# A change to a kernel

A Trainium2 kernel in Tile for eight cores. Each change is traced through the code before it is run; then its result is given, and at the end why.

## The inputs

From the reference program:

~~~python
kernel_name = 'mk_adj_resnorm_d2_adj_r2_fa58e3'
~~~

The reference program's inputs, by name, type and shape, before any split over the cores:

~~~text
x: bfloat16 [128, 128, 128]
adj: bfloat16 [128, 128]
L0_gnn_Wg0: bfloat16 [128, 128]
L0_gnn_bg0: bfloat16 [128]
L0_gnn_Wg1: bfloat16 [128, 128]
L0_gnn_bg1: bfloat16 [128]
L0_gnn_Wih: bfloat16 [4, 512, 128]
L0_gnn_Whh: bfloat16 [4, 512, 128]
L0_gnn_bih: bfloat16 [4, 512]
L0_gnn_bhh: bfloat16 [4, 512]
L1_gnn_W1: bfloat16 [256, 128]
L1_gnn_b1: bfloat16 [256]
L1_gnn_g1: bfloat16 [256]
L1_gnn_be1: bfloat16 [256]
L1_gnn_W2: bfloat16 [128, 256]
L1_gnn_b2: bfloat16 [128]
L1_gnn_g2: bfloat16 [128]
L1_gnn_be2: bfloat16 [128]
~~~

## The kernel

This version passes the check below.

~~~python
import contextlib
import math
import concourse.bass as bass
from concourse import mybir
from concourse.libnrt import (
    PhysicalAddress,
    get_dma_mask_from_physical,
    logical_to_physical_core_id,
)
from concourse.masks import make_identity
BF = mybir.dt.bfloat16
F32 = mybir.dt.float32
I32 = mybir.dt.int32
ALU = mybir.AluOpType
ACTF = mybir.ActivationFunctionType
ENG = mybir.EngineType
AX = mybir.AxisListType
NB = 16
T = 128
D = 128
NROW = NB * T
NTOT = 8 * NROW
EPS = 1e-5
CHUNK = (2, 3, 0, 1)
GW = 256
SKEW = 1
NOP = "nop"
PRE = "pre"
LAG = 2
def input_shard_spec():
    return {"x": (("core_a", "core_b", "hbm"), None, None)}
def _phys(logical, arm):
    return logical_to_physical_core_id(logical, arm.node_id_4, trn_type="TRN2")
def kernel(tc, ins, outs):
    nc = tc.nc
    out = outs[0]
    V, S, P, G = nc.vector, nc.scalar, nc.tensor, nc.gpsimd
    with tc.sbuf_pool(name="const", bufs=1) as cp, tc.sbuf_pool(
        name="work", bufs=4
    ) as wp:
        pools = {}
        stack = contextlib.ExitStack()
        def ptile(nm):
            return pools["a"].tile([128, 2, 512], F32, name=nm, tag="L")
        def btile(nm):
            return pools["b"].tile([128, 512], F32, name=nm, tag="B")
        def mtile(nm):
            return pools["b"].tile([128, 512], F32, name=nm, tag="M", bufs=2)
        adj = cp.tile([128, 128], BF, name="adj")
        xs = [cp.tile([128, 4, D], BF, name=f"xs{k}") for k in range(4)]
        wg = cp.tile([128, 2, 128], BF, name="wg")
        bg = cp.tile([128, 2, 128], BF, name="bg")
        wih = [cp.tile([128, 4, 128], BF, name=f"wih{p}") for p in range(4)]
        whh = [None] + [cp.tile([128, 4, 128], BF, name=f"whh{p}") for p in range(1, 4)]
        bias = cp.tile([128, 4, 4, 128], BF, name="bias")
        w1 = cp.tile([128, 2, 128], BF, name="w1")
        w2 = cp.tile([128, 2, 128], BF, name="w2")
        gb = cp.tile([1, 6, 128], BF, name="gb")
        ones = cp.tile([128, 512], BF, name="ones")
        idf = cp.tile([128, 128], F32, name="idf")
        idb = cp.tile([128, 128], BF, name="idb")
        epsc = cp.tile([128, 1], F32, name="epsc")
        mhalf = cp.tile([128, 4], F32, name="mhalf")
        warm = cp.tile([128, 1], F32, name="warm")
        x_t = ins["x"].rearrange("b t d -> t b d")
        def wload(dst, nm, p):
            nc.sync.dma_start(out=dst[p][:], in_=ins[nm][p, :, :].rearrange("(q j) h -> q j h", j=4))
        nc.sync.dma_start(out=adj[:], in_=ins["adj"][:, :])
        nc.scalar.dma_start(out=xs[0][:], in_=x_t[:, 0:4, :])
        nc.sync.dma_start(out=wg[:, 0, :], in_=ins["L0_gnn_Wg0"][:, :])
        nc.scalar.dma_start(out=xs[1][:], in_=x_t[:, 4:8, :])
        make_identity(nc, idf[:])
        V.memset(epsc[:], EPS)
        V.memset(mhalf[:], -0.5)
        V.memset(bg[:], 0.0)
        V.memset(ones[:], 1.0)
        S.activation(warm[:], epsc[:], ACTF.Sigmoid)
        nc.sync.dma_start(out=bg[0:1, 0, :], in_=ins["L0_gnn_bg0"][:].unsqueeze(0))
        nc.sync.dma_start(out=wg[:, 1, :], in_=ins["L0_gnn_Wg1"][:, :])
        nc.sync.dma_start(out=bg[0:1, 1, :], in_=ins["L0_gnn_bg1"][:].unsqueeze(0))
        wload(wih, "L0_gnn_Wih", 0)
        nc.sync.dma_start(out=xs[2][:], in_=x_t[:, 8:12, :])
        G.memset(bias[:], 0.0)
        for r, nm in ((0, "L0_gnn_bih"), (1, "L0_gnn_bhh")):
            nc.sync.dma_start(
                out=bias[r : r + 1, :, :, :].rearrange("o p g h -> o (p g h)"),
                in_=ins[nm][:, :].flatten().unsqueeze(0),
            )
        nc.sync.dma_start(out=xs[3][:], in_=x_t[:, 12:16, :])
        for p in (1, 2, 3):
            wload(wih, "L0_gnn_Wih", p)
            wload(whh, "L0_gnn_Whh", p)
        nc.sync.dma_start(out=w1[:], in_=ins["L1_gnn_W1"].rearrange("(k p) d -> p k d", p=128))
        nc.sync.dma_start(out=w2[:], in_=ins["L1_gnn_W2"].rearrange("o (k h) -> o k h", k=2))
        nc.sync.dma_start(out=gb[:, 0:2, :], in_=ins["L1_gnn_g1"].rearrange("(o k h) -> o k h", o=1, k=2))
        nc.sync.dma_start(out=gb[:, 2:4, :], in_=ins["L1_gnn_be1"].rearrange("(o k h) -> o k h", o=1, k=2))
        nc.sync.dma_start(out=gb[:, 4, :], in_=ins["L1_gnn_g2"][:].unsqueeze(0))
        nc.sync.dma_start(out=gb[:, 5, :], in_=ins["L1_gnn_be2"][:].unsqueeze(0))
        cen = cp.tile([128, 128], BF, name="cen")
        cen4 = cp.tile([128, 4, 128], BF, name="cen4")
        sel1 = cp.tile([32, 4], F32, name="sel1")
        sel2 = cp.tile([16, 2], F32, name="sel2")
        V.tensor_copy(idb[:], idf[:])
        V.tensor_scalar(cen[:], idf[:], -1.0 / 128, None, ALU.add)
        recv1 = cp.tile([32, 128], F32, name="recv1")
        recv2 = cp.tile([16, 128], F32, name="recv2")
        recv = cp.tile([128, 4, 7, 512], BF, name="recv")
        with tc.collective(
            replica_groups=[list(range(8))],
            shared_outs=[recv1[:], recv2[:], recv[:]],
            sems=6,
        ) as cc:
            pools["a"] = stack.enter_context(tc.psum_pool(name="psa", bufs=4))
            p0 = ptile("p0")
            adjT_ps = p0[:, 0, :].bitcast(BF)[:, 0:128]
            P.transpose(adjT_ps, adj[:], idb[:])
            adjT = cp.tile([128, 128], BF, name="adjT")
            V.tensor_copy(adjT[:], adjT_ps)
            P.matmul(p0[:, 1, 0:128], lhsT=ones[:, 0:128], rhs=adjT[:], start=True, stop=True)
            rsum = cp.tile([128, 128], BF, name="rsum")
            V.tensor_copy(rsum[:], p0[:, 1, 0:128])
            wihT = [cp.tile([128, 4, 128], BF, name=f"wihT{p}") for p in range(4)]
            whhT = [None] + [cp.tile([128, 4, 128], BF, name=f"whhT{p}") for p in range(1, 4)]
            gbias = cp.tile([128, 4], F32, name="gbias")
            w1T = cp.tile([128, 2, 128], BF, name="w1T")
            w2T = cp.tile([128, 2, 128], BF, name="w2T")
            def wtrans(ps, bank, dst, src):
                V.tensor_scalar(src[64:96], src[64:96], 2.0, None, ALU.mult)
                pv = ps[:, bank, :].bitcast(BF)
                for j in range(4):
                    P.transpose(pv[:, j * 128 : (j + 1) * 128], src[:, j, :], idb[:])
                pw = pv[:, 0:512].rearrange("h (j g m) -> h g m j", j=4, g=4)
                dw = dst[:].rearrange("h s (m j) -> h s m j", j=4)
                return (dw, pw)
            def wcopy(dw, pw):
                V.tensor_copy(dw[:, 0:2], pw[:, 2:4])
                V.tensor_copy(dw[:, 2:4], pw[:, 0:2])
            hT = [cp.tile([128, 4, T], BF, name=f"hT{k}") for k in range(4)]
            xc = [cp.tile([128, 4, D], BF, name=f"xc{k}") for k in range(4)]
            x1 = [cp.tile([128, 4, D], BF, name=f"x1_{k}") for k in range(4)]
            z = [cp.tile([128, 2, 512], BF, name=f"z{k}") for k in range(4)]
            bst1 = cp.tile([128, 2, 4, 6], F32, name="bst1")
            ahT = cp.tile([128, 128], BF, name="ahT")
            aff = cp.tile([128, 6], F32, name="aff")
            rsq = 1.0 / math.sqrt(128.0)
            def lstm_step(st, k, p, j, bs):
                nb = len(bs)
                nw = T // p
                N = nb * nw
                win = hT[k][:, bs[0] : bs[0] + nb, 0 : nw * p].rearrange("h b (i p) -> h b i p", p=p)
                src = win[:, :, :, j]
                ns = 3 if j == 0 else 4
                if j == 0:
                    yield PRE
                ps = ptile("pl").rearrange("p a b -> p (a b)")
                def gate(s):
                    return ps[:, s * GW : s * GW + N]
                for s in range(ns):
                    P.matmul(gate(s), lhsT=wihT[p - 1][:, s, :], rhs=src, start=(s % 2 == 0), stop=False)
                    if j == 0 or s > 0:
                        P.matmul(
                            gate(s), lhsT=bias[:, p - 1, CHUNK[s], :], rhs=ones[:, 0:N],
                            start=False, stop=(j == 0 and s in (1, 2)),
                        )
                if j > 0:
                    yield PRE
                    for s in range(4):
                        P.matmul(
                            gate(s), lhsT=whhT[p - 1][:, s, :], rhs=st["h"][:, 0:N], start=False, stop=(s % 2 == 1)
                        )
                gt = wp.tile([128, 4, GW], BF, name="gt", bufs=6)
                pv = ps.rearrange("p (s n) -> p s n", s=4)
                if j == 0:
                    S.activation(gt[:, 0:3, 0:N], pv[:, 0:3, 0:N], ACTF.Sigmoid)
                else:
                    S.activation(gt[:, 0, 0:N], pv[:, 0, 0:N], ACTF.Tanh, bias=gbias[:, p - 1 : p], scale=0.5)
                    S.activation(gt[:, 1:4, 0:N], pv[:, 1:4, 0:N], ACTF.Sigmoid)
                def finish():
                    c = wp.tile([128, GW], BF, name="c", bufs=8)
                    t2 = wp.tile([128, GW], BF, name="t2")
                    if j == 0:
                        V.tensor_scalar(t2[:, 0:N], gt[:, 0, 0:N], 2.0, -1.0, ALU.mult, ALU.add)
                        V.tensor_tensor(c[:, 0:N], t2[:, 0:N], gt[:, 2, 0:N], ALU.mult)
                    else:
                        t1 = wp.tile([128, GW], BF, name="t1")
                        V.tensor_tensor(t2[:, 0:N], gt[:, 0, 0:N], gt[:, 2, 0:N], ALU.mult)
                        V.tensor_tensor(t1[:, 0:N], gt[:, 3, 0:N], st["c"][:, 0:N], ALU.mult)
                        V.tensor_tensor(c[:, 0:N], t1[:, 0:N], t2[:, 0:N], ALU.add)
                    th = wp.tile([128, GW], BF, name="th")
                    S.activation(th[:, 0:N], c[:, 0:N], ACTF.Tanh)
                    if j == p - 1:
                        V.tensor_tensor(
                            src, gt[:, 1, 0:N].rearrange("p (b i) -> p b i", b=nb),
                            th[:, 0:N].rearrange("p (b i) -> p b i", b=nb), ALU.mult,
                        )
                    else:
                        h = wp.tile([128, GW], BF, name="h", bufs=8)
                        V.tensor_tensor(h[:, 0:N], gt[:, 1, 0:N], th[:, 0:N], ALU.mult)
                        st["h"] = h
                    st["c"] = c
                yield finish
            def stream(k):
                fb = [128, 4, 128]
                hv = hT[k][:].rearrange("p b t -> p (b t)")
                ps = ptile("pf")
                for i in range(4):
                    P.matmul(ps[:, 0, i * 128 : (i + 1) * 128], lhsT=xs[k][:, i, :], rhs=adjT[:], start=True, stop=True)
                uT = wp.tile([128, 512], BF, name="uT")
                yield lambda: V.tensor_copy(uT[:], ps[:, 0, :])
                ps2 = ptile("pf2")
                P.matmul(ps2[:, 0, :], lhsT=bg[:, 0, :], rhs=rsum[:].unsqueeze(1).to_broadcast(fb), start=True, stop=False)
                P.matmul(ps2[:, 0, :], lhsT=wg[:, 0, :], rhs=uT[:], start=False, stop=True)
                h0 = wp.tile([128, 512], BF, name="h0")
                yield lambda: S.activation(h0[:], ps2[:, 0, :], ACTF.Relu)
                ps3 = ptile("pf3")
                P.matmul(ps3[:, 0, :], lhsT=ones[:, 0:128], rhs=bg[:, 1, :].unsqueeze(1).to_broadcast(fb), start=True, stop=False)
                for i in range(4):
                    sl = slice(i * 128, (i + 1) * 128)
                    P.matmul(ps3[:, 0, sl], lhsT=h0[:, sl], rhs=wg[:, 1, :], start=False, stop=(i == 3))
                vv = wp.tile([128, 512], BF, name="vv")
                yield lambda: V.tensor_copy(vv[:], ps3[:, 0, :])
                ps4 = ptile("pf4")
                for i in range(4):
                    sl = slice(i * 128, (i + 1) * 128)
                    P.matmul(ps4[:, 0, sl], lhsT=vv[:, sl], rhs=adjT[:], start=True, stop=True)
                def fin():
                    S.activation(hv, ps4[:, 0, :], ACTF.Relu)
                    xm = wp.tile([128, 4], F32, name="xm")
                    V.tensor_reduce(xm[:], xs[k][:], AX.X, ALU.add)
                    G.tensor_scalar(xm[:], xm[:], 1.0 / 128, None, ALU.mult)
                    G.tensor_tensor(xc[k][:], xs[k][:], xm[:].unsqueeze(2).to_broadcast([128, 4, D]), ALU.subtract)
                yield fin
                for h in range(2):
                    yield from lstm_step({}, k, 1, 0, (2 * h, 2 * h + 1))
                for p in (2, 3, 4):
                    st = {}
                    for j in range(p):
                        yield from lstm_step(st, k, p, j, (0, 1, 2, 3))
                py = ptile("py")
                P.matmul(py[:, 0, :], lhsT=idb[:], rhs=xc[k][:], start=True, stop=False)
                for i in range(4):
                    P.matmul(py[:, 0, i * 128 : (i + 1) * 128], lhsT=hT[k][:, i, :], rhs=cen[:], start=False, stop=(i == 3))
                ms = wp.tile([128, 4], F32, name="ms")
                rms = wp.tile([128, 4], F32, name="rms")
                def sumsq():
                    for i in range(4):
                        jk = wp.tile([128, 128], BF, name="jk")
                        S.activation(jk[:], py[:, 0, i * 128 : (i + 1) * 128], ACTF.Square, scale=rsq, accum_out=ms[:, i : i + 1])
                    G.tensor_scalar(ms[:], ms[:], EPS, None, ALU.add)
                    G.tensor_tensor(rms[:], ms[:], mhalf[:], ALU.pow)
                yield sumsq
                if k < 3:
                    yield NOP
                V.tensor_tensor(
                    x1[k][:], py[:, 0, :].rearrange("p (b d) -> p b d", b=4),
                    rms[:].unsqueeze(2).to_broadcast(fb), ALU.mult,
                )
                pa = ptile("pa")
                for i in range(4):
                    P.matmul(pa[:, 0, i * 128 : (i + 1) * 128], lhsT=x1[k][:, i, :], rhs=ahT[:], start=True, stop=True)
                ag = wp.tile([128, 512], BF, name="ag")
                yield lambda: S.activation(ag[:], pa[:, 0, :], ACTF.Copy)
                pz = ptile("pz")
                for q in range(2):
                    P.matmul(pz[:, q, :], lhsT=w1T[:, q, :], rhs=ag[:], start=True, stop=True)
                def zout():
                    for q in range(2):
                        V.bn_stats(bst1[:, q, k, :], pz[:, q, :])
                    S.activation(z[k][:], pz[:], ACTF.Copy)
                yield zout
            def weights():
                V.tensor_scalar(bias[0:2, :, 2, :], bias[0:2, :, 2, :], 2.0, None, ALU.mult)
                ps = ptile("pw0")
                for p in range(4):
                    P.matmul(ps[:, 1, p : p + 1], lhsT=bias[:, p, 2, :], rhs=ones[:, 0:1], start=True, stop=True)
                a0 = wtrans(ps, 0, wihT[0], wih[0])
                def fin0():
                    V.tensor_scalar(gbias[:], ps[:, 1, 0:4], 0.5, None, ALU.mult)
                    wcopy(*a0)
                yield fin0
                for p in (1, 2, 3):
                    ps = ptile("pw")
                    a = wtrans(ps, 0, wihT[p], wih[p])
                    b = wtrans(ps, 1, whhT[p], whh[p])
                    def fin(a=a, b=b):
                        wcopy(*a)
                        wcopy(*b)
                    yield fin
                ps = ptile("pw")
                pb = ps[:, 0, :].bitcast(BF)
                for n, wt in enumerate((w1[:, 0, :], w1[:, 1, :], w2[:, 0, :], w2[:, 1, :])):
                    P.transpose(pb[:, n * 128 : (n + 1) * 128], wt, idb[:])
                def fin():
                    V.tensor_copy(w1T[:].rearrange("p a b -> p (a b)"), pb[:, 0:256])
                    V.tensor_copy(w2T[:].rearrange("p a b -> p (a b)"), pb[:, 256:512])
                yield fin
                for j in range(4):
                    G.tensor_copy(cen4[:, j, :], cen[:])
                for sel, n in ((sel1, 4), (sel2, 2)):
                    V.tensor_reduce(sel[:], idf[0 : 8 * n, 0 : 8 * n].rearrange("p (r n) -> p n r", n=n), AX.X, ALU.add)
                    V.tensor_scalar(sel[:], sel[:], 0.125, None, ALU.mult)
                rs = cp.tile([128, 4], F32, name="rs")
                junk = cp.tile([128, 128], F32, name="junk")
                adi = cp.tile([128, 128], F32, name="adi")
                dg = cp.tile([128, 128], F32, name="dg")
                V.tensor_reduce(rs[:, 0:1], adj[:], AX.X, ALU.add)
                V.tensor_reduce(rs[:, 1:2], adjT[:], AX.X, ALU.add)
                V.tensor_tensor(junk[:], adj[:], idf[:], ALU.mult)
                V.tensor_reduce(rs[:, 2:3], junk[:], AX.X, ALU.add)
                V.tensor_tensor(rs[:, 0:1], rs[:, 0:1], rs[:, 1:2], ALU.add)
                V.tensor_tensor(rs[:, 0:1], rs[:, 0:1], rs[:, 2:3], ALU.subtract)
                G.tensor_tensor(adi[:], adj[:], idf[:], ALU.add)
                dinv = rs[:, 3:4]
                G.tensor_scalar(rs[:, 0:1], rs[:, 0:1], 1.0, None, ALU.add)
                G.tensor_tensor(dinv, rs[:, 0:1], mhalf[:, 0:1], ALU.pow)
                yield lambda: V.tensor_scalar(dg[:], idf[:], dinv, None, ALU.mult)
                p2 = ptile("p2")
                P.matmul(p2[:, 0, 0:128], lhsT=adi[:], rhs=dg[:], start=True, stop=True)
                for n in range(6):
                    P.matmul(p2[:, 1, n : n + 1], lhsT=gb[:, n, :], rhs=ones[0:1, 0:1], start=True, stop=True)
                def fin2():
                    V.tensor_scalar(ahT[:], p2[:, 0, 0:128], dinv, None, ALU.mult)
                    V.tensor_copy(aff[:], p2[:, 1, 0:6])
                yield fin2
            gens = [stream(k) for k in range(4)] + [weights()]
            start = [SKEW * k for k in range(4)] + [2]
            live = [True] * 5
            pend = []
            rnd = 0
            with contextlib.nullcontext():
                cur = [None] * 5
                def flush(k):
                    while any(q == k for q, _ in pend):
                        pend.pop(0)[1]()
                def ahead(k):
                    if live[k] and cur[k] is None:
                        flush(k)
                        cur[k] = next(gens[k], False)
                        live[k] = cur[k] is not False
                while any(live):
                    turn = [k for k in range(5) if live[k] and rnd >= start[k]]
                    for n, k in enumerate(turn):
                        ahead(k)
                        ahead(turn[(n + 1) % len(turn)])
                        if not live[k]:
                            continue
                        fb = next(gens[k]) if cur[k] == PRE else cur[k]
                        cur[k] = None
                        if fb != NOP:
                            pend.append((k, fb))
                        while len(pend) > LAG:
                            pend.pop(0)[1]()
                    rnd += 1
                while pend:
                    pend.pop(0)[1]()
            stack.close()
            pools["b"] = stack.enter_context(tc.psum_pool(name="psb", bufs=6))
            mv1 = cp.tile([128, 2, 2], F32, name="mv1")
            for q in range(2):
                V.bn_aggr(mv1[:, q, :], bst1[:, q, :, :])
            for q in range(2):
                V.scalar_tensor_tensor(
                    mv1[:, q, 1:2], mv1[:, q, 0:1], mv1[:, q, 0:1], mv1[:, q, 1:2], ALU.mult, ALU.add
                )
            pg = mtile("pg")
            P.matmul(pg[0:4, 0:128], lhsT=mv1[:].rearrange("p a b -> p (a b)"), rhs=idf[:], start=True, stop=True)
            st1 = cp.tile([4, 128], F32, name="st1")
            V.tensor_copy(st1[:], pg[0:4, 0:128])
            n1 = cc.remote_dma_broadcast_einops(recv1[:], st1[:], remote_sem=cc.sems[4], repeat="R p f -> S (R p) f")
            x1T = [cp.tile([128, 512], BF, name=f"x1T{k}") for k in range(4)]
            for k in range(4):
                pt = btile("pt")
                pv = pt[:].bitcast(BF)
                for i in range(4):
                    P.transpose(pv[:, i * 128 : (i + 1) * 128], x1[k][:, i, :], idb[:])
                if k % 2:
                    V.tensor_copy(x1T[k][:], pv[:, 0:512])
                else:
                    S.activation(x1T[k][:], pv[:, 0:512], ACTF.Copy)
            def coeffs(mean, ex2, n, nm):
                nm2 = cp.tile([128, n], F32, name=nm + "a")
                std = cp.tile([128, n], F32, name=nm + "c")
                V.scalar_tensor_tensor(nm2[:], mean, -1.0, mean, ALU.mult, ALU.mult)
                V.tensor_tensor(nm2[:], nm2[:], ex2, ALU.add)
                V.tensor_scalar(nm2[:], nm2[:], 0.0, None, ALU.max)
                S.activation(std[:], nm2[:], ACTF.Sqrt, bias=epsc[:])
                V.reciprocal(std[:], std[:])
                return std
            cc.wait_inc(cc.sems[4], n1, acquire=[recv1[:]])
            pr = mtile("pr")
            P.matmul(pr[:, 0:4], lhsT=recv1[:], rhs=sel1[:], start=True, stop=True)
            m1 = cp.tile([128, 2, 2], F32, name="m1")
            V.tensor_copy(m1[:].rearrange("p a b -> p (a b)"), pr[:, 0:4])
            rstd1 = coeffs(m1[:, :, 0], m1[:, :, 1], 2, "bn1")
            sc1 = cp.tile([128, 2], F32, name="sc1")
            sh1 = cp.tile([128, 2], F32, name="sh1")
            ns1 = cp.tile([128, 2], F32, name="ns1")
            V.tensor_tensor(sc1[:], rstd1[:], aff[:, 0:2], ALU.mult)
            V.tensor_tensor(ns1[:], m1[:, :, 0], sc1[:], ALU.mult)
            V.tensor_tensor(sh1[:], aff[:, 2:4], ns1[:], ALU.subtract)
            V.tensor_tensor(ns1[:], ns1[:], aff[:, 2:4], ALU.subtract)
            po = [btile(f"po{k}") for k in range(4)]
            bst = cp.tile([128, 4, 6], F32, name="bst")
            for k in range(4):
                r0 = wp.tile([128, 512], BF, name="r0")
                r1 = wp.tile([128, 512], BF, name="r1")
                S.activation(r0[:], z[k][:, 0, :], ACTF.Relu, bias=sh1[:, 0:1], scale=sc1[:, 0:1])
                V.tensor_scalar(r1[:], z[k][:, 1, :], sc1[:, 1:2], ns1[:, 1:2], ALU.mult, ALU.max)
                pk = po[k][:]
                P.matmul(pk, lhsT=w2T[:, 1, :], rhs=r1[:], start=True, stop=False)
                P.matmul(pk, lhsT=w2T[:, 0, :], rhs=r0[:], start=False, stop=True)
                V.bn_stats(bst[:, k, :], pk)
            mv = cp.tile([128, 2], F32, name="mv")
            V.bn_aggr(mv[:], bst[:])
            st2c = cp.tile([128, 2], F32, name="st2c")
            G.tensor_copy(st2c[:, 0:1], mv[:, 0:1])
            V.scalar_tensor_tensor(st2c[:, 1:2], mv[:, 0:1], mv[:, 0:1], mv[:, 1:2], ALU.mult, ALU.add)
            px = mtile("px")
            P.matmul(px[0:2, 0:128], lhsT=st2c[:], rhs=idf[:], start=True, stop=True)
            st2 = cp.tile([2, 128], F32, name="st2")
            V.tensor_copy(st2[:], px[0:2, 0:128])
            n2 = cc.remote_dma_broadcast_einops(recv2[:], st2[:], remote_sem=cc.sems[5], repeat="R p f -> S (R p) f")
            nml = cp.tile([128, 1], F32, name="nml")
            V.tensor_scalar(nml[:], mv[:, 0:1], -1.0, None, ALU.mult)
            oc = [cp.tile([128, 512], BF, name=f"oc{k}") for k in range(4)]
            for k in range(4):
                pk = po[k][:]
                if k // 2:
                    V.tensor_scalar(oc[k][:], pk, nml[:], None, ALU.add)
                else:
                    S.activation(oc[k][:], pk, ACTF.Identity, bias=nml[:])
            x1v = [t[:].rearrange("p (q j) -> p j q", j=4) for t in x1T]
            ocv = [t[:].rearrange("p (q j) -> p j q", j=4) for t in oc]
            pys = []
            for k in range(4):
                pb = btile("pyo")[:]
                pys.append(pb)
                for j in range(4):
                    P.matmul(pb[:, j * 128 : (j + 1) * 128], lhsT=x1v[k][:, j, :], rhs=idb[:], start=(j == 0), stop=False)
            cc.wait_inc(cc.sems[5], n2, acquire=[recv2[:]])
            P.matmul(px[:, 256:258], lhsT=recv2[:], rhs=sel2[:], start=True, stop=True)
            m2 = cp.tile([128, 2], F32, name="m2")
            V.tensor_copy(m2[:], px[:, 256:258])
            rstd2 = coeffs(m2[:, 0:1], m2[:, 1:2], 1, "bn2")
            sc2 = cp.tile([128, 1], F32, name="sc2")
            dm = cp.tile([128, 1], F32, name="dm")
            dmat = cp.tile([128, 128], BF, name="dmat")
            sh2 = cp.tile([128, 128], BF, name="sh2")
            V.tensor_tensor(dm[:], mv[:, 0:1], m2[:, 0:1], ALU.subtract)
            V.tensor_tensor(sc2[:], rstd2[:], aff[:, 4:5], ALU.mult)
            V.tensor_scalar(dmat[:], cen[:], sc2[:], None, ALU.mult)
            V.scalar_tensor_tensor(dm[:], dm[:], sc2[:], aff[:, 5:6], ALU.mult, ALU.add)
            V.tensor_scalar(sh2[:], ones[:, 0:128], dm[:], None, ALU.mult)
            res = [cp.tile([128, 4, 128], BF, name=f"res{k}") for k in range(4)]
            for k in range(4):
                pb = pys[k]
                for j in range(4):
                    P.matmul(pb[:, j * 128 : (j + 1) * 128], lhsT=ocv[k][:, j, :], rhs=dmat[:], start=False, stop=False)
                P.matmul(pb, lhsT=sh2[:], rhs=cen4[:].rearrange("p a b -> p (a b)"), start=False, stop=True)
                ms = wp.tile([128, 4], F32, name="ms")
                rms = wp.tile([128, 4], F32, name="rms")
                for j in range(4):
                    jk = wp.tile([128, 128], BF, name="jk")
                    S.activation(jk[:], pb[:, j * 128 : (j + 1) * 128], ACTF.Square, scale=rsq, accum_out=ms[:, j : j + 1])
                S.activation(rms[:], ms[:], ACTF.Sqrt, bias=epsc[:])
                V.reciprocal(rms[:], rms[:])
                V.tensor_tensor(
                    res[k][:], pb.rearrange("p (b d) -> p b d", b=4),
                    rms[:].unsqueeze(2).to_broadcast([128, 4, 128]), ALU.mult,
                )
            of = out[:, :, :].flatten().rearrange("(r k q e) -> k q r e", r=8, k=4, q=128)
            for arm in tc.SwitchCoreId([ENG.Pool, ENG.SP], n=256):
                rank = arm.logical % 8
                first = arm.logical - rank
                if rank == 0:
                    cc.wait_entry_barrier(synchronizes=[])
                    inc = sum(
                        bin(get_dma_mask_from_physical(_phys(first + q, arm), arm.pa.phys)).count("1")
                        for q in range(1, 8)
                    )
                    for k in range(4):
                        nc.sync.dma_start(out=of[k, :, 0, :], in_=res[k][:].rearrange("p a b -> p (a b)"))
                        cc.wait_inc(cc.sems[k], inc, acquire=[recv[:, k]])
                        nc.sync.dma_start(out=of[k, :, 1:8, :], in_=recv[:, k])
                else:
                    root = _phys(first, arm)
                    pa = PhysicalAddress.from_phys(root)
                    mask = get_dma_mask_from_physical(arm.pa.phys, root)
                    for k in range(4):
                        cc.remote_dma(
                            recv[:, k, rank - 1, :], res[k][:].rearrange("p a b -> p (a b)"),
                            remote_sem=cc.sems[k], pid=pa.pnc, routing_id=pa.rid, dma_engine_mask=mask,
                        )
        stack.close()
~~~

## The check

Each version is built for the chip and then run in the instruction-level simulator with its race detector on. The run must end, and the outputs must be finite and agree with the reference within bounds. A version can fail by a data race, a semaphore race, a deadlock, NaN or inf, wrong values, a read of memory that it has not written, or a refusal by the build. The simulator fills memory that was never written with NaN and refuses most reads of bytes that still belong to an earlier tile. Tile gives a tile its slot at its first write; tiles of one tag take their slots in the order in which the code first writes them, while other ready work may be reordered; a deadlock over slots is found when the kernel is built. The race detector takes semaphore waits and drains, with what follows from them, as order. Queue order serves between TensorE's matmuls and transposes, except in the row-tile case below; on another engine it does not order a compute instruction's write after an earlier compute instruction's read, whatever the distance. It also counts as data races, when nothing orders them, two engines on one PSUM bank and 32-partition quadrant, reads included; two matmuls from different row tiles of one tiling mode into one bank and quadrant; and two Pool instructions in which different Q7 cores both read or both write the same 16 partitions, the cores being counted from each operand's start partition. A wait on an engine's compute instruction covers its earlier compute instructions. Most reads of SBUF or PSUM bytes last written under another tensor's name are refused, padding included.

## Change 1, to the kernel above

~~~diff
--- before.py
+++ after.py
@@ -69,18 +69,21 @@
         nc.scalar.dma_start(out=xs[0][:], in_=x_t[:, 0:4, :])
         nc.sync.dma_start(out=wg[:, 0, :], in_=ins["L0_gnn_Wg0"][:, :])
         nc.scalar.dma_start(out=xs[1][:], in_=x_t[:, 4:8, :])
-        make_identity(nc, idf[:])
-        V.memset(epsc[:], EPS)
-        V.memset(mhalf[:], -0.5)
-        V.memset(bg[:], 0.0)
-        V.memset(ones[:], 1.0)
-        S.activation(warm[:], epsc[:], ACTF.Sigmoid)
+        cen = cp.tile([128, 128], BF, name="cen")
+        with tc.manual_schedule(engines={ENG.DVE, ENG.Pool, ENG.Activation}):
+            make_identity(nc, idf[:])
+            V.memset(epsc[:], EPS)
+            V.memset(ones[:], 1.0)
+            V.memset(bg[:], 0.0)
+            V.memset(mhalf[:], -0.5)
+            V.tensor_copy(idb[:], idf[:])
+            G.memset(bias[:], 0.0)
+            S.activation(warm[:], epsc[:], ACTF.Sigmoid)
         nc.sync.dma_start(out=bg[0:1, 0, :], in_=ins["L0_gnn_bg0"][:].unsqueeze(0))
         nc.sync.dma_start(out=wg[:, 1, :], in_=ins["L0_gnn_Wg1"][:, :])
         nc.sync.dma_start(out=bg[0:1, 1, :], in_=ins["L0_gnn_bg1"][:].unsqueeze(0))
         wload(wih, "L0_gnn_Wih", 0)
         nc.sync.dma_start(out=xs[2][:], in_=x_t[:, 8:12, :])
-        G.memset(bias[:], 0.0)
         for r, nm in ((0, "L0_gnn_bih"), (1, "L0_gnn_bhh")):
             nc.sync.dma_start(
                 out=bias[r : r + 1, :, :, :].rearrange("o p g h -> o (p g h)"),
@@ -96,12 +99,9 @@
         nc.sync.dma_start(out=gb[:, 2:4, :], in_=ins["L1_gnn_be1"].rearrange("(o k h) -> o k h", o=1, k=2))
         nc.sync.dma_start(out=gb[:, 4, :], in_=ins["L1_gnn_g2"][:].unsqueeze(0))
         nc.sync.dma_start(out=gb[:, 5, :], in_=ins["L1_gnn_be2"][:].unsqueeze(0))
-        cen = cp.tile([128, 128], BF, name="cen")
         cen4 = cp.tile([128, 4, 128], BF, name="cen4")
         sel1 = cp.tile([32, 4], F32, name="sel1")
         sel2 = cp.tile([16, 2], F32, name="sel2")
-        V.tensor_copy(idb[:], idf[:])
-        V.tensor_scalar(cen[:], idf[:], -1.0 / 128, None, ALU.add)
         recv1 = cp.tile([32, 128], F32, name="recv1")
         recv2 = cp.tile([16, 128], F32, name="recv2")
         recv = cp.tile([128, 4, 7, 512], BF, name="recv")
@@ -199,40 +199,45 @@
                         st["h"] = h
                     st["c"] = c
                 yield finish
+            def front(k, h):
+                fb = [128, 2, 128]
+                ps = ptile("pf").rearrange("p a (c n) -> p (a c) n", c=2)
+                for i in range(2):
+                    P.matmul(
+                        ps[:, 0, i * 128 : (i + 1) * 128], lhsT=xs[k][:, 2 * h + i, :], rhs=adjT[:],
+                        start=(i == 0), stop=(i == 1),
+                    )
+                uT = wp.tile([128, 256], BF, name="uT")
+                yield lambda: V.tensor_copy(uT[:], ps[:, 0, :])
+                P.matmul(ps[:, 1, :], lhsT=bg[:, 0, :], rhs=rsum[:].unsqueeze(1).to_broadcast(fb), start=True, stop=False)
+                P.matmul(ps[:, 1, :], lhsT=wg[:, 0, :], rhs=uT[:], start=False, stop=True)
+                h0 = wp.tile([128, 256], BF, name="h0")
+                yield lambda: S.activation(h0[:], ps[:, 1, :], ACTF.Relu)
+                P.matmul(ps[:, 2, :], lhsT=ones[:, 0:128], rhs=bg[:, 1, :].unsqueeze(1).to_broadcast(fb), start=True, stop=False)
+                for i in range(2):
+                    sl = slice(i * 128, (i + 1) * 128)
+                    P.matmul(ps[:, 2, sl], lhsT=h0[:, sl], rhs=wg[:, 1, :], start=False, stop=(i == 1))
+                vv = wp.tile([128, 256], BF, name="vv")
+                yield lambda: V.tensor_copy(vv[:], ps[:, 2, :])
+                for i in range(2):
+                    sl = slice(i * 128, (i + 1) * 128)
+                    P.matmul(ps[:, 3, sl], lhsT=vv[:, sl], rhs=adjT[:], start=(i == 0), stop=(i == 1))
+                hv = hT[k][:, 2 * h : 2 * h + 2, :].rearrange("p b t -> p (b t)")
+                yield lambda: S.activation(hv, ps[:, 3, :], ACTF.Relu)
             def stream(k):
                 fb = [128, 4, 128]
-                hv = hT[k][:].rearrange("p b t -> p (b t)")
-                ps = ptile("pf")
-                for i in range(4):
-                    P.matmul(ps[:, 0, i * 128 : (i + 1) * 128], lhsT=xs[k][:, i, :], rhs=adjT[:], start=True, stop=True)
-                uT = wp.tile([128, 512], BF, name="uT")
-                yield lambda: V.tensor_copy(uT[:], ps[:, 0, :])
-                ps2 = ptile("pf2")
-                P.matmul(ps2[:, 0, :], lhsT=bg[:, 0, :], rhs=rsum[:].unsqueeze(1).to_broadcast(fb), start=True, stop=False)
-                P.matmul(ps2[:, 0, :], lhsT=wg[:, 0, :], rhs=uT[:], start=False, stop=True)
-                h0 = wp.tile([128, 512], BF, name="h0")
-                yield lambda: S.activation(h0[:], ps2[:, 0, :], ACTF.Relu)
-                ps3 = ptile("pf3")
-                P.matmul(ps3[:, 0, :], lhsT=ones[:, 0:128], rhs=bg[:, 1, :].unsqueeze(1).to_broadcast(fb), start=True, stop=False)
-                for i in range(4):
-                    sl = slice(i * 128, (i + 1) * 128)
-                    P.matmul(ps3[:, 0, sl], lhsT=h0[:, sl], rhs=wg[:, 1, :], start=False, stop=(i == 3))
-                vv = wp.tile([128, 512], BF, name="vv")
-                yield lambda: V.tensor_copy(vv[:], ps3[:, 0, :])
-                ps4 = ptile("pf4")
-                for i in range(4):
-                    sl = slice(i * 128, (i + 1) * 128)
-                    P.matmul(ps4[:, 0, sl], lhsT=vv[:, sl], rhs=adjT[:], start=True, stop=True)
-                def fin():
-                    S.activation(hv, ps4[:, 0, :], ACTF.Relu)
-                    xm = wp.tile([128, 4], F32, name="xm")
-                    V.tensor_reduce(xm[:], xs[k][:], AX.X, ALU.add)
-                    G.tensor_scalar(xm[:], xm[:], 1.0 / 128, None, ALU.mult)
-                    G.tensor_tensor(xc[k][:], xs[k][:], xm[:].unsqueeze(2).to_broadcast([128, 4, D]), ALU.subtract)
-                yield fin
+                halves = [front(k, h) for h in range(2)]
+                for _ in range(4):
+                    for f in halves:
+                        yield next(f)
                 for h in range(2):
                     yield from lstm_step({}, k, 1, 0, (2 * h, 2 * h + 1))
                 for p in (2, 3, 4):
+                    if p == 3:
+                        xm = wp.tile([128, 4], F32, name="xm")
+                        V.tensor_reduce(xm[:], xs[k][:], AX.X, ALU.add)
+                        G.tensor_scalar(xm[:], xm[:], 1.0 / 128, None, ALU.mult)
+                        G.tensor_tensor(xc[k][:], xs[k][:], xm[:].unsqueeze(2).to_broadcast([128, 4, D]), ALU.subtract)
                     st = {}
                     for j in range(p):
                         yield from lstm_step(st, k, p, j, (0, 1, 2, 3))
@@ -269,15 +274,19 @@
                     S.activation(z[k][:], pz[:], ACTF.Copy)
                 yield zout
             def weights():
-                V.tensor_scalar(bias[0:2, :, 2, :], bias[0:2, :, 2, :], 2.0, None, ALU.mult)
                 ps = ptile("pw0")
-                for p in range(4):
-                    P.matmul(ps[:, 1, p : p + 1], lhsT=bias[:, p, 2, :], rhs=ones[:, 0:1], start=True, stop=True)
                 a0 = wtrans(ps, 0, wihT[0], wih[0])
                 def fin0():
-                    V.tensor_scalar(gbias[:], ps[:, 1, 0:4], 0.5, None, ALU.mult)
-                    wcopy(*a0)
+                    for d, p0_, p1_ in ((0, 2, 4), (2, 0, 2)):
+                        S.activation(a0[0][:, d : d + 2], a0[1][:, p0_:p1_], ACTF.Copy)
                 yield fin0
+                V.tensor_scalar(bias[0:2, :, 2, :], bias[0:2, :, 2, :], 2.0, None, ALU.mult)
+                for _ in range(2):
+                    yield NOP
+                pgb = ptile("pgb")
+                for p in range(4):
+                    P.matmul(pgb[:, 0, p : p + 1], lhsT=bias[:, p, 2, :], rhs=ones[:, 0:1], start=True, stop=True)
+                yield lambda: V.tensor_scalar(gbias[:], pgb[:, 0, 0:4], 0.5, None, ALU.mult)
                 for p in (1, 2, 3):
                     ps = ptile("pw")
                     a = wtrans(ps, 0, wihT[p], wih[p])
@@ -286,6 +295,8 @@
                         wcopy(*a)
                         wcopy(*b)
                     yield fin
+                    for _ in range(2):
+                        yield NOP
                 ps = ptile("pw")
                 pb = ps[:, 0, :].bitcast(BF)
                 for n, wt in enumerate((w1[:, 0, :], w1[:, 1, :], w2[:, 0, :], w2[:, 1, :])):
@@ -294,6 +305,7 @@
                     V.tensor_copy(w1T[:].rearrange("p a b -> p (a b)"), pb[:, 0:256])
                     V.tensor_copy(w2T[:].rearrange("p a b -> p (a b)"), pb[:, 256:512])
                 yield fin
+                V.tensor_scalar(cen[:], idf[:], -1.0 / 128, None, ALU.add)
                 for j in range(4):
                     G.tensor_copy(cen4[:, j, :], cen[:])
                 for sel, n in ((sel1, 4), (sel2, 2)):
@@ -323,7 +335,7 @@
                     V.tensor_copy(aff[:], p2[:, 1, 0:6])
                 yield fin2
             gens = [stream(k) for k in range(4)] + [weights()]
-            start = [SKEW * k for k in range(4)] + [2]
+            start = [SKEW * k for k in range(4)] + [3]
             live = [True] * 5
             pend = []
             rnd = 0
~~~

### Trace

1. Hunks in order.
   - The prologue: `cen` allocated earlier; identity, memsets, `idb` copy, `G.memset(bias[:], 0.0)` and the warm Sigmoid go inside `tc.manual_schedule`.
   - The old `bias` memset, `idb` copy and `cen` write are removed at their old places.
   - The new generator `front(k, h)`: one `[128,2,512]` tile of tag L seen as four 256-column chunks; `uT`, `h0`, `vv` shrink to 256 columns.
   - `stream` drives two fronts; `xm`/`xc` move before p == 3.
   - `weights`: `wihT[0]` is copied by ScalarE, `gbias` gets its own tile `pgb`, and NOP turns are added.
   - `cen` is now written in `weights`, and its start goes from 2 to 3.

2. Prologue. Is any of these buffers read or DMA-written before its memset? The `bg` DMAs and both `bias` DMAs still come after the block in the code, so Tile orders memset before DMA. `idb` follows `make_identity`, and `warm` follows the `epsc` memset. No instruction waits for a later one in the block, so a fixed order per engine closes no cycle. How `manual_schedule` works inside is not printed; nothing printed makes it drop dependencies.

3. Chunk geometry. `rearrange("p a (c n) -> p (a c) n", c=2)` has strides 512 and 256, which merge to four steps of 256. Chunks 0 and 1 are bank 0, chunks 2 and 3 are bank 1. Broadcast shape `[128, 2, 128]` is 256 columns, equal to the output. Shapes agree.

4. Accumulation bits. Chunk 0: i=0 has start, which clears the bank's bits and writes columns 0..127; i=1 has no start and meets clear bits at 128..255, so it overwrites. This is the first idiom of the Trainium skill's PSUM page. Chunk 1's bias matmul starts, clearing bank 0, but chunk 0 is already complete and only bits are cleared, not data. The `wg` matmul then adds over 256 set columns. Chunk 2 starts with a full-width bias matmul and both `h0` matmuls add. Chunk 3 clears bank 1 and overwrites by halves. Values hold.

5. Bank conflict: chunk 1's bias matmul does not need `uT`, so can it write bank 0 while VectorE reads chunk 0? Both belong to one tile. The copy is yielded, and `ahead(k)` calls `flush(k)` before resuming the generator, so the copy is emitted first. Tile serializes same-bank pairs of two engines within one tensor. The same covers ScalarE's read of chunk 1, and chunk 2's copy against chunk 3's matmuls.

6. Generator count. Each `front` has four yields and `next(f)` is called four times, so no StopIteration arises. `uT`, `ps`, `hv` are local to one front and never rebound. Each lambda is flushed before its consumer matmul, since the other half's `next` also comes after `flush(k)`.

7. Emission order of weights against streams; a read before its writer would see unwritten memory. Stream 0: front rounds 0..7; p=1 halves at rounds 8 and 9; p=2 at 10, 11; p=3 at 12..14; p=4 at 15..18. PRE takes no extra round.
   - Weights: fin0 queued in round 3, flushed in round 4, so `wihT[0]` precedes round 8.
   - `bias` doubling is emitted in round 4, before `pgb` and before every LSTM bias matmul.
   - NOP rounds 4 and 5; `pgb` in round 6; `gbias` at latest round 7, against first use in round 11.
   - p=1 fin queued in round 7, popped by LAG in round 8; first use round 10.
   - NOPs 8, 9; p=2 fin queued in round 10, popped in round 11; first use round 12, the tightest margin.
   - NOPs 11, 12; p=3 fin queued in round 13, popped in round 14; first use round 15.
   - Other streams lag by one round each. All writers precede.

8. Later tail of `weights`. After NOPs 14 and 15, `w1T`/`w2T` are queued in round 16 and flushed in round 17. `cen` is written in that same resumption. Stream 0's `py` matmuls with `rhs=cen[:]` are emitted by the wrap-around `ahead(0)` at the end of round 18. `ahT` is queued in round 18 and popped in round 19; `pa` is emitted at the end of round 20, after the NOP of k < 3. `pz` reads `w1T` later still. `aff` and `cen4` are used only after the loop.

9. `xc` and `xm`. They are now emitted before p=3 matmuls, and `py` reads `xc` after p=4. The Pool operations use all 128 partitions from partition 0, so each core reads its own 16. Closed.

10. `fin0` on ScalarE. Input `a0[1][:, 2:4]` is a bf16 PSUM view with three free dims (2, 32, 4), output `a0[0][:, 0:2]` in SBUF likewise. The mapping 2:4 to 0:2 and 0:2 to 2:4 equals `wcopy`. ScalarE may read PSUM in any dtype at element alignment, and Copy is filler in every table set. `pw0` bank 1 is now neither written nor read.

11. `pgb`: four single-column matmuls, each with start, N=1, all 128 partitions; columns 0..3 keep their data when bits are cleared. The copy reads `[0:4]` only. No unwritten byte is read.

12. Slots of L. Four slots of two banks fill PSUM. Eight fronts are opened in code before the first finishes: is there a cycle? First-write order is p0, s0h0, s0h1, s1h0, s1h1, s2h0, s2h1, s3h0, pw0, s3h1. A fifth holder waits, but a front needs only its own tile and `uT`, `h0`, `vv`. Those tags (4 slots) are first written in queue order, which follows the same front order: in round 2, the s1h1 copy is queued before the s2h0 copy; in round 3, s2h1 before s3h0. So no early holder waits for a later front. For their data, `pw0` and `pw` wait on DMAs, `idb` and, where `wtrans` is used, VectorE's doubling of `src[64:96]`.

13. LSTM tiles in L. A j>0 tile is written in `ahead` before the current stream's j=0 tile, while `gt` goes in turn order, so one pair can invert. Only one such holder stands at a point; the other three slots carry self-contained fronts, weight tiles or earlier steps, which release. `p2` is opened in round 18 before stream 0's `py`, and `pa` needs the earlier `py` and `p2`. No cycle is found.

14. Weighing. The riskiest new access is the p=3 read of `wihT[2]`/`whhT[2]` in round 12, closed by the LAG pop in round 11; next is the shared bank in `front`, closed by same-tensor bank serialization. The residual doubt is the unprinted `manual_schedule` and build-time slot search. The forecast is a pass.

Verdict before the run: it passes the check (chance of passing: 83 in 100).

### Result

The version passed the check.

## Why change 1 passed

A near version read memory that it had not written, or went out of bounds:

~~~text
concourse.bass_interp.WorkerFailure: Worker process crashed during simulation: 1 (exit code 1), 2 (exit code 1), 3 (exit code 1), 4 (exit code 1), 5 (exit code 1), 6 (exit code 1), 7 (exit code 1), 8 (exit code 1)
Worker 1 raised RuntimeError: Attempt to read data for sbuf tensor wihT2_184 (id: 41) accessed memory that's uninitialized
(The other workers' errors are in this exception's `raised`, and on stderr.)
~~~

From that version to this one:

~~~diff
--- before.py
+++ after.py
@@ -282,5 +282,5 @@
                 yield fin0
                 V.tensor_scalar(bias[0:2, :, 2, :], bias[0:2, :, 2, :], 2.0, None, ALU.mult)
-                for _ in range(3):
+                for _ in range(2):
                     yield NOP
                 pgb = ptile("pgb")
@@ -296,5 +296,5 @@
                         wcopy(*b)
                     yield fin
-                    for _ in range(3):
+                    for _ in range(2):
                         yield NOP
                 ps = ptile("pw")
~~~

The weak place is the order in which Python emits the writer of `wihT[2]` and its first reader.

In `weights()`, starting in round 3, `fin0` takes round 3, two `yield NOP` rounds 4 and 5, `gbias` round 6 and p=1 round 7. Two more NOPs take 8 and 9, so the p=2 `fin` is queued in round 10. `while len(pend) > LAG` pops it in round 11. Stream 0 takes rounds 0 to 7 for its fronts, 8 and 9 for p=1, 10 and 11 for p=2. Its p=3, j=0 matmul with `lhsT=wihT[p - 1][:, s, :]` is emitted after PRE in its own turn, first in round 12. The copy comes first, so Tile sees a write before the read.

With `range(3)` in both places, `gbias` falls in round 7, p=1 in 8, and p=2 in 12. Weights takes the last turn of a round, so the read is emitted first; the message names exactly `wihT2`. Either loop alone left at 3 puts p=2 in round 11, popped only in stream 1's turn of round 12, still too late (not run). The rule, that unwritten memory may as a rule not be read, is the check's; the order comes from the code.

On a chip. No chip run of this version is shown, and a pass in the simulator leaves that open.

The trace in hindsight. The forecast was right. Step 7 decided it: p=2 "queued in round 10, popped in round 11; first use round 12" recounts correctly, and the near version fails on that tensor. Its "the tightest margin" is not unique: p=3, popped in 14 and used in 15, ties it. Step 14's "`wihT[2]`/`whhT[2]` in round 12" is false for `whhT[2]`, which is first read at j=1, round 13. Step 2 rested on the unprinted `manual_schedule`, and step 13 on an incomplete slot search; the pass settles both doubts for this version, as far as the build and simulator go.

To carry over. When idle turns are added to a generator that writes weights for others, count the round in which each deferred copy is popped against the round, and the turn within it, in which the first reader's matmul is emitted.
